# Bias additions for the merge residual and the second residual moved from VectorE to accumulating DMAs on the GpSimd queue

A Trainium2 kernel in raw Bass, reviewed for correctness before it was run.

## The reference

~~~python
import numpy as np
import jax
import jax.numpy as jnp
def _softmax(x, axis=-1):
    return jax.nn.softmax(x, axis=axis)
def _gelu(x):
    return jax.nn.gelu(x, approximate=True)
def _silu(x):
    return jax.nn.silu(x)
def _sigmoid(x):
    return jax.nn.sigmoid(x)
def _layernorm(x, axis=-1, eps=1e-05):
    m = jnp.mean(x, axis=axis, keepdims=True)
    v = jnp.var(x, axis=axis, keepdims=True)
    return (x - m) / jnp.sqrt(v + eps)
def _scatter_add(tgt, idx, src, axis=0):
    return tgt.at[idx].add(src)
def _segment_sum(src, seg, n):
    return jax.ops.segment_sum(src, seg, n)
kernel_name = 'mk_adj_resnorm_d2_adj_r2_710379'
def setup_inputs(seed: int=0):
    np.random.seed(seed)
    _w = jnp.asarray
    def _rec_inputs():
        import jax
        import jax.numpy as jnp
        _gk = jax.random.key(seed)
        x = -0.0005207 + 1.001 * jax.random.normal(jax.random.fold_in(_gk, 1), (4096, 128), jnp.float32)
        _a = jax.random.bernoulli(jax.random.fold_in(_gk, 2), 0.000488281, (4096, 4096))
        _a = jnp.logical_or(_a, jnp.swapaxes(_a, -1, -2))
        _a = jnp.logical_or(_a, jnp.eye(4096, dtype=bool))
        _af = _a.astype(jnp.float32)
        _af = _af * jax.random.uniform(jax.random.fold_in(_gk, 3), (4096, 4096), jnp.float32, 0.05, 1)
        adj = _af
        return (x, adj)
    x, adj = _rec_inputs()
    def _L0_gnn_setup():
        import jax, jax.numpy as jnp
        import numpy as np
        N = 4096
        D = 128
        L = 3
        def _cxin_conv(x, a, eps, W, b):
            ax = a @ x
            h = ax + (1.0 + eps[0]) * ax
            for i in range(L):
                h = jax.nn.relu(h @ W[i].T + b[i])
            return h
        key = jax.random.key(seed)
        ks = jax.random.split(key, 8)
        s = 1.0 / np.sqrt(D)
        return {'x1': jax.random.normal(ks[0], (N, D), jnp.float32), 'x2': jax.random.normal(ks[1], (N, D), jnp.float32), 'G1': jax.random.uniform(ks[2], (N, N), jnp.float32), 'G2': jax.random.uniform(ks[3], (N, N), jnp.float32), 'eps1': jnp.zeros((1,), jnp.float32), 'eps2': jnp.zeros((1,), jnp.float32), 'W1': jax.random.normal(ks[4], (L, D, D), jnp.float32) * s, 'b1': jnp.zeros((L, D), jnp.float32), 'W2': jax.random.normal(ks[5], (L, D, D), jnp.float32) * s, 'b2': jnp.zeros((L, D), jnp.float32), 'Wm': jax.random.normal(ks[6], (D, 2 * D), jnp.float32) * (1.0 / np.sqrt(2 * D)), 'bm': jnp.zeros((D,), jnp.float32)}
    _L0_gnn_all = _L0_gnn_setup()
    _L0_gnn_in = {k: v for k, v in _L0_gnn_all.items() if k in ('x2', 'eps1', 'eps2', 'W1', 'b1', 'W2', 'b2', 'Wm', 'bm')}
    del _L0_gnn_all
    def _L1_gnn_setup():
        import jax, jax.numpy as jnp
        import numpy as np
        N, F_IN, F_OUT = (4096, 128, 128)
        key = jax.random.key(seed)
        k1, k2, k3, k4 = jax.random.split(key, 4)
        X = jax.random.normal(k1, (N, F_IN), dtype=jnp.float32)
        A = jax.random.uniform(k2, (N, N), dtype=jnp.float32)
        W = jax.random.normal(k3, (F_OUT, F_IN), dtype=jnp.float32) * (1.0 / np.sqrt(F_IN))
        b = jax.random.normal(k4, (F_OUT,), dtype=jnp.float32) * 0.01
        return {'X': X, 'A': A, 'W': W, 'b': b}
    _L1_gnn_all = _L1_gnn_setup()
    _L1_gnn_in = {k: v for k, v in _L1_gnn_all.items() if k in ('W', 'b')}
    del _L1_gnn_all
    return {'x': x, 'adj': adj, 'L0_gnn_x2': _L0_gnn_in['x2'], 'L0_gnn_eps1': _L0_gnn_in['eps1'], 'L0_gnn_eps2': _L0_gnn_in['eps2'], 'L0_gnn_W1': _L0_gnn_in['W1'], 'L0_gnn_b1': _L0_gnn_in['b1'], 'L0_gnn_W2': _L0_gnn_in['W2'], 'L0_gnn_b2': _L0_gnn_in['b2'], 'L0_gnn_Wm': _L0_gnn_in['Wm'], 'L0_gnn_bm': _L0_gnn_in['bm'], 'L1_gnn_W': _L1_gnn_in['W'], 'L1_gnn_b': _L1_gnn_in['b']}
def reference(x, adj, L0_gnn_x2, L0_gnn_eps1, L0_gnn_eps2, L0_gnn_W1, L0_gnn_b1, L0_gnn_W2, L0_gnn_b2, L0_gnn_Wm, L0_gnn_bm, L1_gnn_W, L1_gnn_b):
    import jax
    import jax.numpy as jnp
    def _L0_gnn_ref(x1, x2, G1, G2, eps1, eps2, W1, b1, W2, b2, Wm, bm):
        import jax, jax.numpy as jnp
        import numpy as np
        N = 4096
        D = 128
        L = 3
        def _cxin_conv(x, a, eps, W, b):
            ax = a @ x
            h = ax + (1.0 + eps[0]) * ax
            for i in range(L):
                h = jax.nn.relu(h @ W[i].T + b[i])
            return h
        out1 = _cxin_conv(x1, G1, eps1, W1, b1)
        out2 = _cxin_conv(x2, G2, eps2, W2, b2)
        merged = jnp.concatenate((out1, out2), axis=1)
        return merged @ Wm.T + bm
    def _L1_gnn_ref(X, A, W, b):
        import jax, jax.numpy as jnp
        import numpy as np
        N, F_IN, F_OUT = (4096, 128, 128)
        A_hat = A + jnp.eye(A.shape[0], dtype=A.dtype)
        deg = jnp.sum(A_hat, axis=1)
        d = jnp.where(deg > 0, jax.lax.rsqrt(deg), 0.0)
        A_norm = d[:, None] * A_hat * d[None, :]
        out = A_norm @ X
        out = out @ W.T + b
        return out
    x = _layernorm(x + _L0_gnn_ref(x, L0_gnn_x2, adj, adj, L0_gnn_eps1, L0_gnn_eps2, L0_gnn_W1, L0_gnn_b1, L0_gnn_W2, L0_gnn_b2, L0_gnn_Wm, L0_gnn_bm), axis=-1)
    x = _layernorm(x + _L1_gnn_ref(x, adj, L1_gnn_W, L1_gnn_b), axis=-1)
    return x
_drawn_inputs = setup_inputs
def setup_inputs(seed=0):
    import zlib
    import numpy as np
    out = dict(_drawn_inputs(seed))
    spreads = {'L0_gnn_b1': (0.0, 0.1), 'L0_gnn_b2': (0.0, 0.1), 'L0_gnn_bm': (0.0, 0.1)}
    factors = {'L1_gnn_b': 6.937}
    for name, (base, spread) in spreads.items():
        noise = np.random.default_rng([zlib.crc32(name.encode()), seed]).standard_normal(out[name].shape)
        drawn = base * np.exp(spread * noise) if base else spread * noise
        out[name] = jnp.asarray(drawn.astype(out[name].dtype))
    for name, factor in factors.items():
        out[name] = (out[name] * factor).astype(out[name].dtype)
    return out
~~~

## The kernel before

This version passed the check below.

Parts that the change does not touch are left out, as marked.

~~~python
from contextlib import ExitStack
import concourse.bass as bass
from concourse import mybir
F32 = mybir.dt.float32
F32R = mybir.dt.float32r
ALU = mybir.AluOpType
ACT = mybir.ActivationFunctionType
P = 128
N = 4096
QUARTERS = 4
QW = N // QUARTERS
KB = QW // P
HB = KB // 2
JB = N // P
PAIRS = JB // 2
CW = 512
CH = QW // CW
M = 2 * CH
LAYERS = 3
RAW = 4
RAW2 = 4
SPLIT = 4
SPLIT2 = SPLIT + 2
LN_EPS = 1e-5
LAST = QUARTERS - 1
QUADS = tuple((0, 1, LAST * 2 + c) + tuple(m for m in range(2, JB // 4) if m != LAST * 2 + c) for c in range(CH))
HALF_UNITS = JB // CH
TW = CW // 2
TAIL = ((0, 4), (4, 6), (6, 8))
TINY = 1.1754944e-38
W1_AT = 0
W2_AT = W1_AT + LAYERS * P
WM_AT = W2_AT + LAYERS * P
WO_AT = WM_AT + 2 * P
BM_AT = WO_AT + P
BO_AT = BM_AT + P
B1_AT = BO_AT + P
B2_AT = B1_AT + LAYERS
EPS_AT = B2_AT + LAYERS
BMC_AT = EPS_AT + 2
PARAMS = BMC_AT + 1
PE_DENSE = ({3: 0, 5: 1, 8: 2}, {1: 0, 3: 1, 5: 2})
PE_MERGE = (10, 6)
DVE_SPLIT_H = {4: 1, 6: 2}
PE_PROJECT = 1
PE_WARM = 8
AHEAD_OF_PE = (SPLIT, SPLIT2)
ACT_EVACUATE = (2, 2)
ACT_RELU = ({k + SPLIT: l for k, l in PE_DENSE[0].items()}, {4: 0, 6: 1, 7: 2})
DVE_RESIDUAL = (PE_MERGE[0] + SPLIT, PE_MERGE[1] + SPLIT)
STATISTICS = (2, 2)
TB = 32
GROUPS = P // TB
DVE_AGGREGATE = tuple(k + 1 + KB // s for k, s in zip(DVE_RESIDUAL, STATISTICS))
DVE_DEGREES = (DVE_RESIDUAL[0] + 1, 13)
DVE_FACTORS = (DVE_AGGREGATE[0] + 2, 16)
ACT_NORM_LAST = 29
PE_MERGE_ACROSS = 11
ACT_MERGED = PE_MERGE_ACROSS + SPLIT
DVE_MERGED = ACT_MERGED + 1
DVE_RESIDUAL_ACROSS = 22
STATISTICS_ACROSS = 4
DVE_AGGREGATE_ACROSS = DVE_RESIDUAL_ACROSS + 1 + KB // STATISTICS_ACROSS
ACT_NORM_ACROSS = DVE_AGGREGATE_ACROSS + 3
DVE_TURN = (5, 2)
DVE_BASE = 10
DVE_BASE_LAST = 25
ACT_NORM = (22, 20)
ACT_COPY_AY = 3
DVE_MAKE_Y = (KB + 4, 2 * KB + 4, 3 * KB + 3, 23)
NORM_BLOCKS = (2, 2)
ACT_ROUND_Y = tuple(k + 1 for k in DVE_MAKE_Y)
DVE_SPLIT_Y = tuple(k + 2 for k in DVE_MAKE_Y)
DVE_SECOND_BASE = DVE_SPLIT_Y[:2] + (JB + 26, 2 * JB + 28)
AHEAD = 3
AHEAD2 = 5
DVE_RESIDUAL2 = PE_PROJECT + SPLIT2
DVE_STATISTICS2 = DVE_RESIDUAL2 + KB
ACT_SQUARES = DVE_STATISTICS2 + 1
DVE_VARIANCE2 = ACT_SQUARES + KB
DVE_SHIFT2 = DVE_VARIANCE2 + 2
ACT_NORM2 = DVE_SHIFT2 + 1
X_PIECES = [(0, 0, 2), (0, 2, 4), (0, 4, KB), (1, 0, HB), (1, HB, KB), (2, 0, KB), (3, 0, KB)]
X_PIECE_AT = {KB * q + k: i for i, (q, k, _) in enumerate(X_PIECES)}
X_PIECE_START = [2 * P * P * sum(k1 - k0 for _, k0, k1 in X_PIECES[:i]) for i in range(len(X_PIECES))]
FIRST_TILE = [(0, 0, 0), (0, 0, 2), (0, 1, 0), (0, 1, 2), (0, 0, 1), (1, 0, 0),
              (1, 1, 0), (1, 0, 1), (0, 1, 1), (1, 1, 1), (1, 0, 2), (1, 1, 2)]
SECOND_TILE = [(b, c, k) for c in range(CH) for b in range(2) for k in (0, 2)]
SECOND_TILE += [(b, c, 1) for c in range(CH) for b in range(2)]
WOVEN = 3 * KB
FIRST_ENDS = JB + KB - 1
SLOT1 = (4, 5, 0, 1, 6, 2, 3, 7)
X_AFTER = {1: 1, 3: 2, 5: 3, 8: 4, 13: 5, 20: 6}
def build(nc, a_t, head, early, x12, rows, params, scratch, scratch_merged, out):
    with ExitStack() as ctx:
        def sb(name, shape, dt=F32):
            return ctx.enter_context(nc.sbuf_tensor(name, shape, dt))
        def sem(name):
            return ctx.enter_context(nc.semaphore(name))
        x1hi = sb("x1hi", [P, QUARTERS, QW], F32R)
        x1lo = sb("x1lo", [P, QUARTERS, QW], F32R)
        with ExitStack() as first_use:
            x2s = first_use.enter_context(nc.sbuf_tensor("x2s", [P, QUARTERS, 2, QW], F32R))
            hlo = first_use.enter_context(nc.sbuf_tensor("hlo", [P, M, CW], F32R))
# ... lines 105 to 107 left out
        with ExitStack() as first_layer:
            rowsum = first_layer.enter_context(nc.sbuf_tensor("rowsum", [P, QW], F32))
            turned = first_layer.enter_context(nc.sbuf_tensor("turned", [P, QW], F32))
        alo_extra = sb("alo_extra", [P, SPLIT2 - SPLIT, QW], F32R)
        x2hi, x2lo = x2s[:, :, 0, :], x2s[:, :, 1, :]
        xn = sb("xn", [P, QUARTERS, QW])
        raw = sb("raw", [P, RAW, 2, QW])
        with ExitStack() as until_turned:
            rowsum_all = until_turned.enter_context(nc.sbuf_tensor("rowsum_all", [P, QW], F32))
        ahi_extra = [sb("ahi_extra0", [P, QW], F32R)]
        with ExitStack() as first_merges:
            wmhi = first_merges.enter_context(nc.sbuf_tensor("wmhi", [P, 2 * P], F32R))
            wmlo = first_merges.enter_context(nc.sbuf_tensor("wmlo", [P, 2 * P], F32R))
        ahi_extra.append(sb("ahi_extra1", [P, QW], F32R))
        with ExitStack() as whole:
            h = whole.enter_context(nc.sbuf_tensor("h", [P, M, CW], F32))
# ... lines 124 to 126 left out
        hhi = sb("hhi", [P, M, CW], F32R)
        xb = sb("xb", [P, KB, P])
        z = sb("z", [P, KB, P])
        whi = sb("whi", [P, WM_AT], F32R)
        wlo = sb("wlo", [P, WM_AT], F32R)
        identity = sb("identity", [P, P])
        blank = sb("blank", [P, P])
        par = sb("par", [P, PARAMS])
        partial = sb("partial", [P, QW // TB])
        regrouped = sb("regrouped", [P, GROUPS, QW // TB])
# ... lines 137 to 156 left out
        ps = [ctx.enter_context(nc.psum_tensor(f"ps{i}", [P, CW], F32)) for i in range(M)]
        pd = ctx.enter_context(nc.psum_tensor("pd", [P, M, CW], F32))
# ... lines 159 to 247 left out
        def woven(p):
            if WOVEN <= p < WOVEN + KB:
                return 1, p - WOVEN
            if WOVEN + KB <= p <= FIRST_ENDS:
                return 0, p - KB
            return divmod(p, JB)
        def raw_tile(layer, n):
            p = n // 2
            if layer == 0:
                return raw[:, p % RAW, n % 2, :]
            p = SLOT1[p % (RAW + RAW2)]
            return raw[:, p, n % 2, :] if p < RAW else raw2[:, p - RAW, n % 2, :]
        def wait_raw1(eng, q, n):
            s, turn = SLOT1[n // 2 % (RAW + RAW2)], n // 2 // (RAW + RAW2)
# ... lines 262 to 266 left out
        def unit(n):
            c, i = n // HALF_UNITS, n % HALF_UNITS
            return c, 4 * QUADS[c][i // 2] + 2 * (i % 2)
        def wait_unit(eng, n):
            s, turn = n // 2 % (RAW + RAW2), n // 2 // (RAW + RAW2)
# ... lines 272 to 275 left out
        def squares_of(n):
            c, j = unit(n)
            k = j - LAST * KB - c * KB // CH
            return [t * CW + (k + t) * P for t in range(2)] if 0 <= k < KB // CH else []
        def identities_last(n):
            return LAST * KB + sum(len(squares_of(i)) for i in range(n + 1))
        def slot(layer, q, n):
            return (q * JB + n) % SPLIT2 if layer == 1 else n % SPLIT
        def ring_hi(layer, q, n):
            i = slot(layer, q, n)
            return ahi[:, i, :] if i < SPLIT else ahi_extra[SPLIT2 - 1 - i][:, :]
        def ring_lo(layer, q, n):
            i = slot(layer, q, n)
            return alo_extra[:, i - SPLIT, :] if i >= SPLIT else alo[:, i, :]
        def used_ahead(layer, q, n):
            at = q * JB + (layer * QUARTERS * JB + n + 1)
            if layer == 1 and q * JB + n >= SPLIT:
                return at - SPLIT2 if q * JB + n >= SPLIT2 else 0
            return at - SPLIT
        def identities(q, n):
            return q * KB + min(max(n - q * KB + 1, 0), KB)
        def bias_rows(at):
            return par[:, at:at + P].rearrange("p (o d) -> p o d", o=1).to_broadcast([P, KB, P])
        def quarter(t, q):
            if isinstance(q, int):
                return t[:, q, :].rearrange("p (k d) -> p k d", d=P)
            return t[:, bass.ds(q, 1), :].rearrange("p o (k d) -> p (o k) d", d=P)
        block = ctx.enter_context(nc.Block())
        @block.sync
        def _(sp):
            def load_x(i):
                q, k0, k1 = X_PIECES[i]
# ... lines 308 to 311 left out
                place = 2 * (q % 2)
                sp.dma_start(xn[:, place:place + 2, k0 * P:k1 * P], x_piece(i)).then_inc(x_in[i], 16)
            _, k0, k1 = X_PIECES[0]
            for c in range(CH):
                sp.dma_start(raw[:, 0, 0, c * CW:(c + 1) * CW], head[c]).then_inc(half_in[c], 16)
                if c == CH - 1:
                    sp.dma_start(xn[:, 1, k0 * P:k1 * P], x_piece(0)[1]).then_inc(x2_in, 16)
            sp.dma_start(raw[:, 0, 1], early[0]).then_inc(raw_in[0], 16)
            load_x(1)
            for p in range(1, RAW):
                sp.dma_start(raw[:, p, 0], early[2 * p - 1]).then_inc(even_in[p], 16)
                sp.dma_start(raw[:, p, 1], early[2 * p]).then_inc(raw_in[p], 16)
                if p in (1, 3):
                    load_x(2 + p // 2)
                if p == 3:
                    load_x(4)
            sp.dma_start(par[:, :], params).then_inc(params_in, 16)
            def load(dst, p):
                src = a_t[p] if isinstance(p, int) else a_t[bass.ds(p, 1)].rearrange("o p t i -> (o p) t i")
                return sp.dma_start(dst, src)
            def load0(g, s):
                sp.wait_ge(raw_used, g * RAW + (s + 1 - RAW))
# ... lines 334 to 337 left out
            def spread_partial(q):
                sp.wait_ge(partial_ready, q + 1)
                sp.dma_start(scratch, partial[:, :]).then_inc(scratch_written, 16)
            def gather_partial(q):
                sp.wait_ge(scratch_written, q * 16 + 16)
                source = scratch.rearrange("(g r) b -> r g b", g=GROUPS)
                for to in range(GROUPS):
                    sp.dma_start(regrouped[to * TB:(to + 1) * TB, :, :], source).then_inc(regrouped_in, 16)
            def load_base(q):
                if not (isinstance(q, int) and q == 0):
                    sp.wait_ge(z_ready, q)
                src = rows[q] if isinstance(q, int) else rows[bass.ds(q, 1)].rearrange("o p w -> (o p) w")
                sp.dma_start(xb[:, :, :], src.rearrange("p (k d) -> p k d", d=P)).then_inc(xb_in, 16)
            def spread_merged(q):
                sp.wait_ge(merged_turned, q + 1)
                sp.dma_start(scratch_merged, turned[:, :]).then_inc(merged_spread, 16)
            def gather_merged(q):
                sp.wait_ge(merged_spread, q * 16 + 16)
# ... lines 356 to 419 left out
            for m in range(PAIRS):
# ... lines 421 to 425 left out
                for r, done in enumerate((unit_in[i], landed)):
                    sp.dma_start(dst[:, r, :].rearrange("p (t w) -> p t w", w=CW),
                                 a_t[pair + r][:, :, c * CW:(c + 1) * CW]).then_inc(done, 16)
            for g, (k0, k1) in enumerate(TAIL):
                sp.wait_ge(tail_ready[g], 1)
# ... lines 431 to 433 left out
        def _(pe):
# ... lines 435 to 503 left out
            def merge_across(q):
# ... lines 505 to 510 left out
                mm.then_inc(merge_done, 1)
            def mlp_step(q, n, plan, turned=False):
                if n in PE_DENSE[plan]:
                    if n == min(PE_DENSE[plan]):
# ... lines 515 to 611 left out
        def _(act):
# ... lines 613 to 654 left out
            def evacuate(q):
                for m in range(M):
# ... lines 657 to 660 left out
                    act.activation(h[:, m, :], ps[m][:, :], ACT.Identity,
                                   scale=gain[:, m // CH:m // CH + 1]).then_inc(h_ready, 1)
            def relu(q, l, plan, turned):
                for m in range(M):
                    wait(act, dense_done, q * (LAYERS * M) + (M * l + m + 1))
                    at = (B1_AT, B2_AT)[m // CH] + l
                    act.activation(h[:, m, :], pd[:, m, :], ACT.Relu,
                                   bias=par[:, at:at + 1]).then_inc(h_ready, 1)
                    if plan == 0 and (turned or l < LAYERS - 1):
                        round_h(q, l + 1, m)
                    if plan == 1 and l < LAYERS - 1:
                        act.activation(hhi[:, m, :], pd[:, m, :], ACT.Relu,
                                       bias=par[:, at:at + 1]).then_inc(hhi_ready, 1)
            def normalise(done, dst, ready, blocks):
                wait(act, norm_ready, done)
# ... lines 676 to 680 left out
            def merged_to_sbuf(q):
                wait(act, merge_done, q + 1)
                for c in range(CH):
                    act.activation(h[:, c, :], pd[:, c, :], ACT.Identity,
                                   bias=par[:, BMC_AT:BMC_AT + 1]).then_inc(merged_out, 1)
            def mlp_step(q, n, plan, turned=False):
                if n == ACT_EVACUATE[plan]:
                    evacuate(q)
# ... lines 689 to 705 left out
            def last_y(blocks):
# ... lines 707 to 712 left out
                if k == KB - 1:
                    i.then_inc(yt_ready, 1)
            def round_y(g):
                act.wait_ge(yt_ready, g + 1)
                act.wait_ge(block_used, (QUARTERS - 1) * JB + KB * (g + 1))
                act.activation(x1hi[:, g, :], yt[:, :, :].rearrange("p k d -> p (k d)"),
# ... lines 719 to 778 left out
            _, k0, k1 = X_PIECES[0]
            act.dma_start(xn[:, 0, k0 * P:k1 * P], x_piece(0)[0]).then_inc(x_in[0], 16)
            layer0_quarter(0, None)
            act.wait_ge(params_in, 16)
            act.wait_ge(gain_ready, 1)
            act.activation(whi[:, :], par[:, 0:WM_AT], ACT.Copy).then_inc(whi_ready, 1)
            act.activation(wmhi[:, :], par[:, WM_AT:WO_AT], ACT.Copy).then_inc(wmhi_ready, 1)
            with act.Fori(1, QUARTERS - 1) as q:
                layer0_quarter(q, q - 1)
# ... lines 788 to 802 left out
        def _(dve):
            def split_x(i, pair=(0, 1)):
                q, k0, k1 = X_PIECES[i]
                for b in pair:
                    if i == 0 and b == 0:
                        dve.wait_ge(x1_rounded, 1)
                    else:
                        dve.wait_ge(x_hi, 2 * i + b)
                    dve.tensor_tensor(x_lo_parts[b][:, q, k0 * P:k1 * P], xn[:, 2 * (q % 2) + b, k0 * P:k1 * P],
                                      as_f32(x_hi_parts[b][:, q, k0 * P:k1 * P]), ALU.subtract).then_inc(x_split, 1)
            def split_a(q, layer, n):
                if layer == 0 and n < 2 and isinstance(q, int) and q == 0:
# ... lines 815 to 819 left out
                    if n == 0:
                        split_x(0, (1,))
                    return
                wait(dve, hi_ready, q * JB + (layer * QUARTERS * JB + n + 1))
                dve.tensor_tensor(ring_lo(layer, q, n), raw_tile(layer, n),
                                  as_f32(ring_hi(layer, q, n)), ALU.subtract).then_inc(lo_ready, 1)
            def sum_rows(q, n):
                tile = raw_tile(0, n)
                if n == 1:
                    wait(dve, raw_used, q * PAIRS)
                    dve.tensor_tensor(rowsum[:, :], raw[:, 0, 0, :], tile, ALU.add).then_inc(raw_used, 1)
                elif n % 2 == 0 and n:
                    wait(dve, raw_used, q * PAIRS + n // 2)
                    dve.tensor_tensor(rowsum[:, :], rowsum[:, :], tile, ALU.add).then_inc(rowsum_step, 1)
                elif n % 2:
                    wait(dve, rowsum_step, q * (PAIRS - 1) + n // 2)
                    to = rowsum_all if n == JB - 1 else rowsum
                    dve.tensor_tensor(to[:, :], rowsum[:, :], tile, ALU.add).then_inc(raw_used, 1)
            def split_h(q, l, m, plan):
                if plan == 1:
                    wait(dve, h_ready, q * (4 * M) + (M * l + m + 1))
                wait(dve, hhi_ready, splits_ahead(q) + (M * (l - plan) + m + 1))
                dve.tensor_tensor((hlo, h_rest)[plan][:, m, :], h[:, m, :], as_f32(hhi[:, m, :]),
                                  ALU.subtract).then_inc(hlo_ready, 1)
            def residual_bias(q):
                wait(dve, xb_in, q * 16 + 16)
                dve.tensor_tensor(xb[:, :, :], xb[:, :, :], bias_rows(BM_AT), ALU.add).then_inc(xb_ready, 1)
            def residual(q):
                wait(dve, merge_done, q + 1)
                wait(dve, xb_ready, q - 1)
                wait(dve, xn_ready, q * 2)
                dve.tensor_tensor(z[:, :, :], merged, xb[:, :, :], ALU.add).then_inc(z_ready, 1)
            def turn_merged(q):
                wait(dve, merged_out, q * CH + CH)
                dve.transpose(turned[:, :], h[:, 0:CH, :].rearrange("p c w -> p (c w)")).then_inc(merged_turned, 1)
            def residual_across(q):
                wait(dve, merged_in, (q + 1) * (16 * GROUPS))
                wait(dve, xb_in, q * 16 + 16)
                wait(dve, xn_ready, q * 2)
                dve.tensor_tensor(z[:, :, :], h[:, CH:M, :].rearrange("p c (k d) -> p (c k) d", d=P), xb[:, :, :],
                                  ALU.add).then_inc(z_ready, 1)
            def turn_rowsums(q):
                wait(dve, raw_used, q * PAIRS + PAIRS)
                dve.transpose((outn if q is LAST else turned)[:, :], rowsum_all[:, :]).then_inc(turned_ready, 1)
            def add_turned(q):
                wait(dve, turned_ready, q + 1)
                lines = (outn if q is LAST else turned)[:, :].rearrange("p (b r) -> p b r", r=TB)
                dve.tensor_reduce(partial[:, :], lines,
                                  mybir.AxisListType.X, ALU.add).then_inc(partial_ready, 1)
            def degrees(q):
                wait(dve, regrouped_in, (q + 1) * (16 * GROUPS))
                dve.tensor_reduce(together[:, :], regrouped[:, :, :].rearrange("p g b -> p b g"),
                                  mybir.AxisListType.X, ALU.add).then_inc(together_ready, 1)
                wait(dve, together_ready, q + 1)
                dve.tensor_tensor(own[:, :], together[:, :], my_group[:, :], ALU.mult).then_inc(own_ready, 1)
                wait(dve, own_ready, q + 1)
                dve.tensor_reduce(degree[:, :], own[:, :].rearrange("p (k g) -> p k g", g=GROUPS),
                                  mybir.AxisListType.X, ALU.add).then_inc(degree_ready, 1)
                wait(dve, degree_ready, q + 1)
                dve.tensor_scalar(degc[:, :], degree[:, :], 1.0, TINY, ALU.add, ALU.max).then_inc(deg_ready, 1)
                dve.tensor_scalar(degpos[:, :], degree[:, :], 1.0, 0.0, ALU.add, ALU.is_gt).then_inc(deg_ready, 1)
            def degree_factors(q):
                wait(dve, degpow_ready, q + 1)
# ... lines 883 to 897 left out
            def variances(aggregated, r=slice(0, KB)):
                wait(dve, stats_ready, aggregated)
                dve.tensor_scalar(vareps[:, r], mv[:, r, 1], LN_EPS, None, ALU.add).then_inc(var_ready, 1)
            def shifts(done, r=slice(0, KB)):
                wait(dve, rstd_ready, done)
                dve.scalar_tensor_tensor(out=nshift[:, r], in0=mv[:, r, 0], scalar=-1.0, in1=rstd[:, r],
                                         op0=ALU.mult, op1=ALU.mult).then_inc(norm_ready, 1)
            def mlp_step(q, n, plan, turned=False):
                if plan == 0:
                    if n in (ACT_EVACUATE[0] + 1, ACT_EVACUATE[0] + 2):
                        for m in range(CH):
                            split_h(q, 0, CH * (n - ACT_EVACUATE[0] - 1) + m, 0)
                if plan == 0 and n in ACT_RELU[0] and (turned or ACT_RELU[0][n] < LAYERS - 1):
                    for m in range(M):
                        split_h(q, ACT_RELU[0][n] + 1, m, 0)
                if n == DVE_TURN[plan]:
                    turn_rowsums(q)
                if n == DVE_TURN[plan] + 1 - plan:
                    add_turned(q)
                if plan == 0 and not turned and n == DVE_BASE:
                    residual_bias(q)
                if turned and n == DVE_MERGED:
                    turn_merged(q)
                at, size = DVE_RESIDUAL[plan] + 1, STATISTICS[plan]
                aggregated = DVE_AGGREGATE[plan]
                if turned:
                    at, size = DVE_RESIDUAL_ACROSS + 1, STATISTICS_ACROSS
                    aggregated = DVE_AGGREGATE_ACROSS
                if n == at - 1:
                    if turned:
                        residual_across(q)
                    else:
# ... lines 930 to 948 left out
            def make_y(g):
                dve.wait_ge(xn_ready, 2 * (g + 1))
                dve.wait_ge(d_ready, g + 1)
                if g:
                    dve.wait_ge(yhi_ready, g)
                else:
                    dve.wait_ge(dense_done, (QUARTERS - 1) * LAYERS * M)
                d = dall[:, g, :].rearrange("p (k o) -> p k o", o=1).to_broadcast([P, KB, P])
                dve.tensor_tensor(yt[:, :, :], quarter(xn, g), d, ALU.mult).then_inc(yt_ready, 1)
            def split_y(g):
                dve.wait_ge(yhi_ready, g + 1)
                dve.tensor_tensor(quarter(x1lo, g), yt[:, :, :], as_f32(quarter(x1hi, g)),
                                  ALU.subtract).then_inc(y_ready, 1)
            def second_base(g):
                dve.tensor_tensor(quarter(xn, g), quarter(xn, g), bias_rows(BO_AT), ALU.add).then_inc(base_ready, 1)
            def y_step(n, quarters):
                for g in quarters:
                    if g < LAST and n == DVE_MAKE_Y[g]:
                        make_y(g)
                    if n == DVE_SPLIT_Y[g]:
                        split_y(g)
                    if g < 2 and n == DVE_SECOND_BASE[g]:
                        second_base(g)
            def add_identity(q, n):
                wait_raw1(dve, q, n)
                k = n % KB
                square = raw_tile(1, n)[:, k * P:(k + 1) * P]
                dve.tensor_tensor(square, square, identity[:, :], ALU.add).then_inc(identity_added, 1)
            def add_identities_last(n):
                wait_unit(dve, n)
                for at in squares_of(n):
                    square = raw_tile(1, n)[:, at:at + P]
                    dve.tensor_tensor(square, square, identity[:, :], ALU.add).then_inc(identity_added, 1)
            def residual2(q, k):
                if k == 0:
                    dve.wait_ge(project_done, q + 1)
                    dve.wait_ge(base_ready, q + 1)
                    dve.wait_ge(xn_ready, 2 * QUARTERS)
                    wait(dve, out_ready, q * 2)
                i = dve.scalar_tensor_tensor(out=z[:, k, :], in0=merged[:, k, :], scalar=dall[:, q, k:k + 1],
                                             in1=xn[:, q, k * P:(k + 1) * P], op0=ALU.mult, op1=ALU.add,
                                             accum_out=zsum[:, k:k + 1])
                if k == KB - 1:
                    i.then_inc(z_ready, 1)
            def finish_step(q, n):
                if 0 <= n - DVE_RESIDUAL2 < KB:
# ... lines 995 to 998 left out
                if n == DVE_VARIANCE2:
                    wait(dve, squares_ready, (q + 1) * KB)
                    dve.tensor_scalar(vareps[:, :], squares[:, :], 1.0 / P, LN_EPS,
                                      ALU.mult, ALU.add).then_inc(var_ready, 1)
                if n == DVE_SHIFT2:
                    wait(dve, rstd_ready, q + (QUARTERS + 1))
                    wait(dve, nmean_ready, q + 1)
                    dve.tensor_tensor(nshift[:, :], nmean[:, :], rstd[:, :], ALU.mult).then_inc(norm_ready, 1)
            def layer0_quarter(q, before):
                for n in range(JB):
                    if before is not None and n == (DVE_AGGREGATE[0] if q is LAST else DVE_AGGREGATE_ACROSS):
                        statistics_taken(before * KB + KB)
                    split_a(q, 0, n)
                    if before is None and n in X_AFTER:
                        split_x(X_AFTER[n])
                    sum_rows(q, n)
                    if before is not None:
                        mlp_step(before, n, 0, q is not LAST)
                    if q is QUARTERS - 1:
                        if n == DVE_BASE_LAST:
                            residual_bias(q)
                        y_step(n, range(QUARTERS - 1))
                        if n >= JB - KB:
                            add_identity(0, n + KB - JB)
            def layer1_first():
                for p in range(2 * JB):
                    split_a(p // JB, 1, p % JB)
                    if p < JB:
                        mlp_step(LAST, p, 1)
                        y_step(p, (LAST,))
                        if p in DVE_SPLIT_H:
                            for m in range(M):
                                split_h(LAST, DVE_SPLIT_H[p], m, 1)
                    finish_step(0, p - FIRST_ENDS - 1)
                    if p == DVE_SECOND_BASE[2]:
                        second_base(2)
                    if JB <= p and (p - JB + AHEAD2) // KB == 1:
                        add_identity(1, p - JB + AHEAD2)
            def layer1_quarter(q, before):
                for n in range(JB):
                    split_a(q, 1, n)
                    if before == 1:
                        finish_step(0, n + 2 * JB - FIRST_ENDS - 1)
                    finish_step(before, n)
                    if q * JB + n == DVE_SECOND_BASE[3]:
                        second_base(3)
                    if q == LAST:
                        for i in range(0 if n == 0 else n + AHEAD2, min(n + AHEAD2 + 1, JB)):
                            if squares_of(i):
                                add_identities_last(i)
                    elif (n + AHEAD2) // KB == q:
                        add_identity(q, n + AHEAD2)
            dve.memset(blank[:, :], 0.0).then_inc(blank_ready, 1)
            _, k0, k1 = X_PIECES[0]
            dve.wait_ge(x_in[0], 16)
            dve.tensor_scalar(x1hi[:, 0, k0 * P:k1 * P], xn[:, 0, k0 * P:k1 * P], 1.0, None,
                              ALU.mult).then_inc(x1_rounded, 1)
            split_x(0, (0,))
            layer0_quarter(0, None)
            dve.wait_ge(const_ready, 2 + GROUPS)
            dve.wait_ge(params_in, 16)
            dve.tensor_scalar(gain[:, :], par[:, EPS_AT:EPS_AT + 2], 1.0, 1.0, ALU.add, ALU.add).then_inc(gain_ready, 1)
            dve.wait_ge(whi_ready, 1)
            dve.tensor_tensor(wlo[:, :], par[:, 0:WM_AT], as_f32(whi[:, :]), ALU.subtract).then_inc(wlo_ready, 1)
            dve.wait_ge(wmhi_ready, 1)
            dve.tensor_tensor(wmlo[:, :], par[:, WM_AT:WO_AT], as_f32(wmhi[:, :]), ALU.subtract).then_inc(wmlo_ready, 1)
            with dve.Fori(1, QUARTERS - 1) as q:
                layer0_quarter(q, q - 1)
            layer0_quarter(QUARTERS - 1, QUARTERS - 2)
            layer1_first()
            for q in range(2, QUARTERS):
                layer1_quarter(q, q - 1)
            dve.wait_ge(base_ready, QUARTERS)
            dve.wait_ge(xn_ready, 2 * QUARTERS)
            dve.wait_ge(out_ready, LAST * 2)
            for g, (k0, k1) in enumerate(TAIL):
                if g == 2:
                    dve.wait_ge(ay_copied, LAST * CH + 3)
                    dve.wait_ge(block_used, 2 * QUARTERS * JB)
                    for k in range(k0, k1):
                        at = (k - HB) * P
                        dve.tensor_tensor(h[:, 1, at:at + P], ps[0][:, at - TW:at - TW + P], h[:, 1, at:at + P],
                                          ALU.add).then_inc(ay_added, 1)
                    shifts(2 * QUARTERS + 1, slice(*TAIL[1]))
                for k in range(k0, k1):
                    if k == k0 or g == 2:
                        dve.wait_ge(project_done, LAST + 1 + g + (k - k0))
                    i = dve.scalar_tensor_tensor(out=z[:, k, :], in0=merged_last(k), scalar=dall[:, LAST, k:k + 1],
                                                 in1=xn[:, LAST, k * P:(k + 1) * P], op0=ALU.mult, op1=ALU.add)
                i.then_inc(z_ready, 1)
                dve.wait_ge(z_ready, QUARTERS + LAST + 1 + g)
# ... lines 1090 to 1098 left out
            for k in range(*TAIL[2]):
                i = dve.tensor_scalar(outn[:, k * P:(k + 1) * P], z[:, k, :], mv[:, k, 0:1], rstd[:, k:k + 1],
                                      ALU.subtract, ALU.mult)
            i.then_inc(tail_ready[2], 1)
        @block.gpsimd
        def _(pool):
            def degree_power(q):
                wait(pool, deg_ready, q * 2 + 2)
                pool.tensor_tensor(degpow[:, :], degc[:, :], halves[:, :], ALU.pow).then_inc(degpow_ready, 1)
            def norm_power(done, r=slice(0, KB)):
                wait(pool, var_ready, done)
                pool.tensor_tensor(rstd[:, r], vareps[:, r], halves[:, r], ALU.pow).then_inc(rstd_ready, 1)
            pool.memset(identity[:, :], 0.0).then_inc(const_step, 1)
            pool.wait_ge(const_step, 1)
            pool.affine_select(out=identity[:, :], in_=identity[:, :], compare_op=ALU.not_equal, fill=1.0,
                               base=0, pattern=[[-1, P]], channel_multiplier=1).then_inc(warm_ready, 1)
            pool.wait_ge(warm_ready, 1)
            pool.memset(halves[:, :], -0.5).then_inc(const_ready, 2)
            pool.memset(my_group[:, :], 0.0).then_inc(const_step, 1)
            pool.wait_ge(const_step, 2)
            of_group = my_group[:, :].rearrange("p (k g) -> p k g", g=GROUPS)
            for g in range(GROUPS):
                pool.memset(of_group[g * TB:(g + 1) * TB, :, g], 1.0).then_inc(const_ready, 1)
            pool.wait_ge(const_ready, 2 + GROUPS)
            with pool.Fori(0, QUARTERS - 1) as q:
                degree_power(q)
                norm_power(q + 1)
            degree_power(QUARTERS - 1)
            norm_power(QUARTERS)
            for q in range(QUARTERS - 1):
                norm_power(q + QUARTERS + 1)
            for g, (k0, k1) in enumerate(TAIL):
                norm_power(2 * QUARTERS + g, slice(k0, k1))
_OUT = (N, P)
def kernel(**inputs):
    import numpy as np
    import concourse.bacc as bacc
    from concourse.bass_utils import run_bass_kernel_spmd
    x = {k: np.asarray(v) for k, v in inputs.items()}
    a = x["adj"].reshape(QUARTERS, P, KB, QUARTERS, P, KB // 2, 2)
    a_t = np.ascontiguousarray(a.transpose(0, 3, 5, 4, 6, 2, 1)).reshape(QUARTERS * PAIRS, P, 2, QW)
    def layers(w):
        return w.transpose(2, 0, 1).reshape(P, LAYERS * P)
    rows = lambda v: np.broadcast_to(v.reshape(1, -1), (P, v.size))
    params = np.ascontiguousarray(np.concatenate([
        layers(x["L0_gnn_W1"]), layers(x["L0_gnn_W2"]),
        x["L0_gnn_Wm"].reshape(P, 2, P).transpose(2, 1, 0).reshape(P, 2 * P),
        x["L1_gnn_W"].T, rows(x["L0_gnn_bm"]), rows(x["L1_gnn_b"]),
        x["L0_gnn_b1"].T, x["L0_gnn_b2"].T, rows(x["L0_gnn_eps1"]), rows(x["L0_gnn_eps2"]),
        x["L0_gnn_bm"].reshape(P, 1),
    ], axis=1))
    head = np.ascontiguousarray(a_t[0][:, 0].reshape(P, CH, CW).transpose(1, 0, 2))
    early = np.ascontiguousarray(a_t[:RAW].transpose(0, 2, 1, 3).reshape(2 * RAW, P, QW)[1:])
    x12 = np.stack([x["x"].reshape(QUARTERS, P, QW), x["L0_gnn_x2"].reshape(QUARTERS, P, QW)], axis=2)
    arrays = {
        "a_t": a_t,
        "head": head,
        "early": early,
        "x12": np.concatenate([(x12[q].transpose(1, 0, 2) if i == 0 else x12[q])[:, :, k0 * P:k1 * P].reshape(-1)
                               for i, (q, k0, k1) in enumerate(X_PIECES)]),
        "rows": np.ascontiguousarray(x["x"].reshape(QUARTERS, P, QW)),
        "params": params,
    }
    nc = bacc.Bacc("TRN2", target_bir_lowering=False, num_devices=1)
    aps = [nc.dram_tensor(k, v.shape, F32, kind="ExternalInput").ap() for k, v in arrays.items()]
    scratch = nc.dram_tensor("scratch", (P, QW // TB), F32).ap()
    out = nc.dram_tensor("out", (QUARTERS, P, QW), F32, kind="ExternalOutput").ap()
    scratch_merged = nc.dram_tensor("scratch_merged", (P, QW), F32).ap()
    build(nc, *aps, scratch, scratch_merged, out)
    r = run_bass_kernel_spmd(nc, [arrays], core_ids=[0])
    return r.results[0]["out"].reshape(_OUT)
~~~

## The change

The change takes six wide additions off VectorE: the merge bias added to `xb` for the last two quarters, and the output bias added to `xn` for all four quarters. Each becomes a GpSimd DMA with `accum_op=ALU.add` from a pre-tiled DRAM array, `bias_merge` or `bias_out`, landing in place. `xb_ready` and `base_ready` now count DMA completions in steps of 16. The two broadcast bias blocks leave `params`, and the GpSimd program is partly unrolled so that the DMAs sit between its power operations.

~~~diff
--- before.py
+++ after.py
@@ -31,11 +31,9 @@
 W1_AT = 0
 W2_AT = W1_AT + LAYERS * P
 WM_AT = W2_AT + LAYERS * P
 WO_AT = WM_AT + 2 * P
-BM_AT = WO_AT + P
-BO_AT = BM_AT + P
-B1_AT = BO_AT + P
+B1_AT = WO_AT + P
 B2_AT = B1_AT + LAYERS
 EPS_AT = B2_AT + LAYERS
 BMC_AT = EPS_AT + 2
 PARAMS = BMC_AT + 1
@@ -62,17 +60,14 @@
 STATISTICS_ACROSS = 4
 DVE_AGGREGATE_ACROSS = DVE_RESIDUAL_ACROSS + 1 + KB // STATISTICS_ACROSS
 ACT_NORM_ACROSS = DVE_AGGREGATE_ACROSS + 3
 DVE_TURN = (5, 2)
-DVE_BASE = 10
-DVE_BASE_LAST = 25
 ACT_NORM = (22, 20)
 ACT_COPY_AY = 3
 DVE_MAKE_Y = (KB + 4, 2 * KB + 4, 3 * KB + 3, 23)
 NORM_BLOCKS = (2, 2)
 ACT_ROUND_Y = tuple(k + 1 for k in DVE_MAKE_Y)
 DVE_SPLIT_Y = tuple(k + 2 for k in DVE_MAKE_Y)
-DVE_SECOND_BASE = DVE_SPLIT_Y[:2] + (JB + 26, 2 * JB + 28)
 AHEAD = 3
 AHEAD2 = 5
 DVE_RESIDUAL2 = PE_PROJECT + SPLIT2
 DVE_STATISTICS2 = DVE_RESIDUAL2 + KB
@@ -90,9 +85,9 @@
 WOVEN = 3 * KB
 FIRST_ENDS = JB + KB - 1
 SLOT1 = (4, 5, 0, 1, 6, 2, 3, 7)
 X_AFTER = {1: 1, 3: 2, 5: 3, 8: 4, 13: 5, 20: 6}
-def build(nc, a_t, head, early, x12, rows, params, scratch, scratch_merged, out):
+def build(nc, a_t, head, early, x12, rows, bias_merge, bias_out, params, scratch, scratch_merged, out):
     with ExitStack() as ctx:
         def sb(name, shape, dt=F32):
             return ctx.enter_context(nc.sbuf_tensor(name, shape, dt))
         def sem(name):
@@ -293,10 +288,8 @@
                 return at - SPLIT2 if q * JB + n >= SPLIT2 else 0
             return at - SPLIT
         def identities(q, n):
             return q * KB + min(max(n - q * KB + 1, 0), KB)
-        def bias_rows(at):
-            return par[:, at:at + P].rearrange("p (o d) -> p o d", o=1).to_broadcast([P, KB, P])
         def quarter(t, q):
             if isinstance(q, int):
                 return t[:, q, :].rearrange("p (k d) -> p k d", d=P)
             return t[:, bass.ds(q, 1), :].rearrange("p o (k d) -> p (o k) d", d=P)
@@ -840,14 +833,11 @@
                     wait(dve, h_ready, q * (4 * M) + (M * l + m + 1))
                 wait(dve, hhi_ready, splits_ahead(q) + (M * (l - plan) + m + 1))
                 dve.tensor_tensor((hlo, h_rest)[plan][:, m, :], h[:, m, :], as_f32(hhi[:, m, :]),
                                   ALU.subtract).then_inc(hlo_ready, 1)
-            def residual_bias(q):
-                wait(dve, xb_in, q * 16 + 16)
-                dve.tensor_tensor(xb[:, :, :], xb[:, :, :], bias_rows(BM_AT), ALU.add).then_inc(xb_ready, 1)
             def residual(q):
                 wait(dve, merge_done, q + 1)
-                wait(dve, xb_ready, q - 1)
+                dve.wait_ge(xb_ready, 16 * (q - 1))
                 wait(dve, xn_ready, q * 2)
                 dve.tensor_tensor(z[:, :, :], merged, xb[:, :, :], ALU.add).then_inc(z_ready, 1)
             def turn_merged(q):
                 wait(dve, merged_out, q * CH + CH)
@@ -913,10 +903,8 @@
                 if n == DVE_TURN[plan]:
                     turn_rowsums(q)
                 if n == DVE_TURN[plan] + 1 - plan:
                     add_turned(q)
-                if plan == 0 and not turned and n == DVE_BASE:
-                    residual_bias(q)
                 if turned and n == DVE_MERGED:
                     turn_merged(q)
                 at, size = DVE_RESIDUAL[plan] + 1, STATISTICS[plan]
                 aggregated = DVE_AGGREGATE[plan]
@@ -958,18 +946,14 @@
             def split_y(g):
                 dve.wait_ge(yhi_ready, g + 1)
                 dve.tensor_tensor(quarter(x1lo, g), yt[:, :, :], as_f32(quarter(x1hi, g)),
                                   ALU.subtract).then_inc(y_ready, 1)
-            def second_base(g):
-                dve.tensor_tensor(quarter(xn, g), quarter(xn, g), bias_rows(BO_AT), ALU.add).then_inc(base_ready, 1)
             def y_step(n, quarters):
                 for g in quarters:
                     if g < LAST and n == DVE_MAKE_Y[g]:
                         make_y(g)
                     if n == DVE_SPLIT_Y[g]:
                         split_y(g)
-                    if g < 2 and n == DVE_SECOND_BASE[g]:
-                        second_base(g)
             def add_identity(q, n):
                 wait_raw1(dve, q, n)
                 k = n % KB
                 square = raw_tile(1, n)[:, k * P:(k + 1) * P]
@@ -981,9 +965,9 @@
                     dve.tensor_tensor(square, square, identity[:, :], ALU.add).then_inc(identity_added, 1)
             def residual2(q, k):
                 if k == 0:
                     dve.wait_ge(project_done, q + 1)
-                    dve.wait_ge(base_ready, q + 1)
+                    dve.wait_ge(base_ready, 16 * (q + 1))
                     dve.wait_ge(xn_ready, 2 * QUARTERS)
                     wait(dve, out_ready, q * 2)
                 i = dve.scalar_tensor_tensor(out=z[:, k, :], in0=merged[:, k, :], scalar=dall[:, q, k:k + 1],
                                              in1=xn[:, q, k * P:(k + 1) * P], op0=ALU.mult, op1=ALU.add,
@@ -1014,10 +998,8 @@
                     sum_rows(q, n)
                     if before is not None:
                         mlp_step(before, n, 0, q is not LAST)
                     if q is QUARTERS - 1:
-                        if n == DVE_BASE_LAST:
-                            residual_bias(q)
                         y_step(n, range(QUARTERS - 1))
                         if n >= JB - KB:
                             add_identity(0, n + KB - JB)
             def layer1_first():
@@ -1029,20 +1011,16 @@
                         if p in DVE_SPLIT_H:
                             for m in range(M):
                                 split_h(LAST, DVE_SPLIT_H[p], m, 1)
                     finish_step(0, p - FIRST_ENDS - 1)
-                    if p == DVE_SECOND_BASE[2]:
-                        second_base(2)
                     if JB <= p and (p - JB + AHEAD2) // KB == 1:
                         add_identity(1, p - JB + AHEAD2)
             def layer1_quarter(q, before):
                 for n in range(JB):
                     split_a(q, 1, n)
                     if before == 1:
                         finish_step(0, n + 2 * JB - FIRST_ENDS - 1)
                     finish_step(before, n)
-                    if q * JB + n == DVE_SECOND_BASE[3]:
-                        second_base(3)
                     if q == LAST:
                         for i in range(0 if n == 0 else n + AHEAD2, min(n + AHEAD2 + 1, JB)):
                             if squares_of(i):
                                 add_identities_last(i)
@@ -1067,9 +1045,9 @@
             layer0_quarter(QUARTERS - 1, QUARTERS - 2)
             layer1_first()
             for q in range(2, QUARTERS):
                 layer1_quarter(q, q - 1)
-            dve.wait_ge(base_ready, QUARTERS)
+            dve.wait_ge(base_ready, 16 * QUARTERS)
             dve.wait_ge(xn_ready, 2 * QUARTERS)
             dve.wait_ge(out_ready, LAST * 2)
             for g, (k0, k1) in enumerate(TAIL):
                 if g == 2:
@@ -1104,8 +1082,18 @@
         def _(pool):
             def degree_power(q):
                 wait(pool, deg_ready, q * 2 + 2)
                 pool.tensor_tensor(degpow[:, :], degc[:, :], halves[:, :], ALU.pow).then_inc(degpow_ready, 1)
+            def add_merge_bias(q):
+                pool.wait_ge(xb_in, 16 * q + 16)
+                pool.dma_start(xb[:, :, :].rearrange("p k d -> p (k d)"), bias_merge,
+                               accum_op=ALU.add).then_inc(xb_ready, 16)
+            def add_out_bias(g):
+                if g < LAST:
+                    pool.wait_ge(yt_ready, g + 1)
+                else:
+                    pool.wait_ge(xn_ready, 2 * QUARTERS)
+                pool.dma_start(xn[:, g, :], bias_out, accum_op=ALU.add).then_inc(base_ready, 16)
             def norm_power(done, r=slice(0, KB)):
                 wait(pool, var_ready, done)
                 pool.tensor_tensor(rstd[:, r], vareps[:, r], halves[:, r], ALU.pow).then_inc(rstd_ready, 1)
             pool.memset(identity[:, :], 0.0).then_inc(const_step, 1)
@@ -1119,13 +1107,20 @@
             of_group = my_group[:, :].rearrange("p (k g) -> p k g", g=GROUPS)
             for g in range(GROUPS):
                 pool.memset(of_group[g * TB:(g + 1) * TB, :, g], 1.0).then_inc(const_ready, 1)
             pool.wait_ge(const_ready, 2 + GROUPS)
-            with pool.Fori(0, QUARTERS - 1) as q:
+            with pool.Fori(0, LAST - 1) as q:
                 degree_power(q)
                 norm_power(q + 1)
-            degree_power(QUARTERS - 1)
+            add_merge_bias(LAST - 1)
+            degree_power(LAST - 1)
+            norm_power(LAST)
+            add_merge_bias(LAST)
+            for g in range(LAST):
+                add_out_bias(g)
+            degree_power(LAST)
             norm_power(QUARTERS)
+            add_out_bias(LAST)
             for q in range(QUARTERS - 1):
                 norm_power(q + QUARTERS + 1)
             for g, (k0, k1) in enumerate(TAIL):
                 norm_power(2 * QUARTERS + g, slice(k0, k1))
@@ -1142,9 +1137,9 @@
     rows = lambda v: np.broadcast_to(v.reshape(1, -1), (P, v.size))
     params = np.ascontiguousarray(np.concatenate([
         layers(x["L0_gnn_W1"]), layers(x["L0_gnn_W2"]),
         x["L0_gnn_Wm"].reshape(P, 2, P).transpose(2, 1, 0).reshape(P, 2 * P),
-        x["L1_gnn_W"].T, rows(x["L0_gnn_bm"]), rows(x["L1_gnn_b"]),
+        x["L1_gnn_W"].T,
         x["L0_gnn_b1"].T, x["L0_gnn_b2"].T, rows(x["L0_gnn_eps1"]), rows(x["L0_gnn_eps2"]),
         x["L0_gnn_bm"].reshape(P, 1),
     ], axis=1))
     head = np.ascontiguousarray(a_t[0][:, 0].reshape(P, CH, CW).transpose(1, 0, 2))
@@ -1156,8 +1151,10 @@
         "early": early,
         "x12": np.concatenate([(x12[q].transpose(1, 0, 2) if i == 0 else x12[q])[:, :, k0 * P:k1 * P].reshape(-1)
                                for i, (q, k0, k1) in enumerate(X_PIECES)]),
         "rows": np.ascontiguousarray(x["x"].reshape(QUARTERS, P, QW)),
+        "bias_merge": np.tile(x["L0_gnn_bm"].reshape(1, -1), (P, KB)),
+        "bias_out": np.tile(x["L1_gnn_b"].reshape(1, -1), (P, KB)),
         "params": params,
     }
     nc = bacc.Bacc("TRN2", target_bir_lowering=False, num_devices=1)
     aps = [nc.dram_tensor(k, v.shape, F32, kind="ExternalInput").ap() for k, v in arrays.items()]
~~~

## The check

The check is the build for the chip, then a run in the instruction-level simulator with its race detector on. The run must end, and the outputs must be finite and agree with the reference within bounds. The ways it can end:

A. it passes
B. a data race: two accesses to the same memory (SBUF, PSUM or DRAM) that nothing orders, a PSUM bank conflict among them
C. a semaphore race: a wait that different increments can meet, or an increment or clear that is not ordered with a wait and can change what the wait sees
D. deadlock or hang: instructions wait on each other for ever, whether the build finds the cycle, the simulator stops, or the run times out
E. NaN or inf turns up in an output or on the way
F. wrong values: finite, but they differ from the reference by more than the check allows
G. a read of memory that was never written or still holds another tile's data, or an access out of bounds
H. the build refuses the kernel: no space, an operand or instruction that the hardware rules do not allow, or a check of the builder such as low-precision accumulation
I. the chip stops the program with an error

## The review, before the run

**Parameter layout.** Removing `BM_AT` and `BO_AT` moves `B1_AT` to `WO_AT + P`. The host list drops the same two blocks, and `BMC_AT` still points at the last column. The visible users of `bias_rows` are all removed. Safe.

**Shapes and numerics.** `np.tile(..., (P, KB))` gives [128, 1024] fp32. That matches `xb` flattened and `xn[:, g, :]`, with the same bias repeated per block. There is no cast, and accumulation is issued from GpSimd, the only queue allowed to do it. The arithmetic remains an fp32 add.

**`xb`.**
- `add_merge_bias(2)` waits `xb_in` at 48 and `add_merge_bias(3)` waits at 64. `load_base(q)` waits `z_ready` at q, so these loads are serial.
- `residual(2)` waits `xb_ready` at 16 and raises `z_ready` to 3, which releases `load_base(3)` and then the second bias DMA. `residual(3)` waits at 32.
- The two `xb_ready` increments are therefore fully ordered, and no write overlaps a read.

**`xn` write after read.**
- For g < 3 the DMA waits `yt_ready` at g + 1, which `make_y(g)` raises after reading `xn`.
- For g = 3 it waits `xn_ready` at 8 instead. `last_y` is not shown. `ACT_ROUND_Y[3]` is 24 while `ACT_NORM_LAST` is 29, so the last y is apparently built from `z` before `xn` is written. `residual2` also waits `xn_ready` at 8 before overwriting `z`, which agrees. Probably safe.

**GpSimd order.**
- `Fori(0, LAST - 1)` covers q = 0 and 1. Quarters 2 and 3 are unrolled with the same thresholds, `norm_power(3)` and `norm_power(4)`.
- The wait for `yt_ready` at 3 needs `make_y(2)` at n = 27 of the last layer-0 quarter. Its factors come from `degree_power(2)` and `norm_power(3)`, both earlier on GpSimd.
- `degree_power(3)` is not needed until layer 1.
- `xb_in` at 48 and 64 was formerly awaited by VectorE at n = 10 and n = 25, so SP must reach those loads by then. No cycle found.

**`base_ready`: the place that deserves the least trust.**
- Formerly four in-order VectorE increments of 1. Now four DMAs add 16 each to one semaphore.
- `for g in range(LAST): add_out_bias(g)` issues DMAs 0, 1 and 2 separated only by `yt_ready` waits. `add_out_bias(LAST)` follows after `xn_ready`. None of these waits covers an earlier bias DMA's completion, and no `make_y` waits on `base_ready`.
- GpSimd passes `norm_power(3)` at roughly n = 20, when `yt_ready` is already about 2. DMAs 0 and 1 can then go out back to back.
- `residual2(0, 0)` waits `base_ready` at 16 and reads `xn[:, 0]`. That 16 can come from DMA 0, from DMA 1, or from a mix of their per-engine increments. The waits at 32 and 48 have the same fault; only the tail's 64 requires all four.
- The Trainium skill's DMA page says that completion through one queue is not ordered, and that two in-flight DMAs sharing a semaphore can satisfy a wait early. It advises one semaphore per in-flight slot.
- The rest of the kernel follows that: `x_in[i]`, `half_in[c]`, `even_in[p]` and `raw_in[p]` are separate, and the four `regrouped_in` DMAs are awaited only as a full group.
- Values would probably be right in simulated time, because the reads come near p = 47 of layer 1. A detector judging order rather than time has grounds to object. If it treats one queue as completing in order, the kernel passes.

**Space.** `par` shrinks by 1 KiB per partition and no SBUF tensor is added.

A 30%, B 10%, C 48%, D 3%, E 1%, F 2%, G 1%, H 4%, I 1%

Forecast: C

## The result

The version failed with a semaphore race.

~~~text
SemaphoreRace: DVE (I-5457) waits for semaphore $177 base_ready >= 16, which can be met by Pool (I-5796) (incremented it to 16) and also by Pool (I-5806) (incremented it to 64): on hardware the wait may pass after either.
~~~

## The repair

A later version passed the same check. Against the failing version:

~~~diff
--- before.py
+++ after.py
@@ -202,19 +202,19 @@
         var_ready = sem("var_ready")
         rstd_ready = sem("rstd_ready")
         norm_ready = sem("norm_ready")
         xn_ready = sem("xn_ready")
         degpow_ready = sem("degpow_ready")
         d_ready = sem("d_ready")
         yt_ready = sem("yt_ready")
         y_scales_ready = sem("y_scales_ready")
         yhi_ready = sem("yhi_ready")
-        base_ready = sem("base_ready")
+        base_in = [sem(f"base_in{g}") for g in range(QUARTERS)]
         y_ready = sem("y_ready")
         identity_added = sem("identity_added")
         ay_done = sem("ay_done")
         ay_copied = sem("ay_copied")
         project_done = sem("project_done")
         out_ready = sem("out_ready")
         out_written = sem("out_written")
         tail_ready = [sem(f"tail_ready{g}") for g in range(len(TAIL))]
         tail_written = sem("tail_written")
@@ -960,19 +960,19 @@
                 dve.tensor_tensor(square, square, identity[:, :], ALU.add).then_inc(identity_added, 1)
             def add_identities_last(n):
                 wait_unit(dve, n)
                 for at in squares_of(n):
                     square = raw_tile(1, n)[:, at:at + P]
                     dve.tensor_tensor(square, square, identity[:, :], ALU.add).then_inc(identity_added, 1)
             def residual2(q, k):
                 if k == 0:
                     dve.wait_ge(project_done, q + 1)
-                    dve.wait_ge(base_ready, 16 * (q + 1))
+                    dve.wait_ge(base_in[q], 16)
                     dve.wait_ge(xn_ready, 2 * QUARTERS)
                     wait(dve, out_ready, q * 2)
                 i = dve.scalar_tensor_tensor(out=z[:, k, :], in0=merged[:, k, :], scalar=dall[:, q, k:k + 1],
                                              in1=xn[:, q, k * P:(k + 1) * P], op0=ALU.mult, op1=ALU.add,
                                              accum_out=zsum[:, k:k + 1])
                 if k == KB - 1:
                     i.then_inc(z_ready, 1)
             def finish_step(q, n):
                 if 0 <= n - DVE_RESIDUAL2 < KB:
@@ -1040,19 +1040,19 @@
             dve.tensor_tensor(wlo[:, :], par[:, 0:WM_AT], as_f32(whi[:, :]), ALU.subtract).then_inc(wlo_ready, 1)
             dve.wait_ge(wmhi_ready, 1)
             dve.tensor_tensor(wmlo[:, :], par[:, WM_AT:WO_AT], as_f32(wmhi[:, :]), ALU.subtract).then_inc(wmlo_ready, 1)
             with dve.Fori(1, QUARTERS - 1) as q:
                 layer0_quarter(q, q - 1)
             layer0_quarter(QUARTERS - 1, QUARTERS - 2)
             layer1_first()
             for q in range(2, QUARTERS):
                 layer1_quarter(q, q - 1)
-            dve.wait_ge(base_ready, 16 * QUARTERS)
+            dve.wait_ge(base_in[LAST], 16)
             dve.wait_ge(xn_ready, 2 * QUARTERS)
             dve.wait_ge(out_ready, LAST * 2)
             for g, (k0, k1) in enumerate(TAIL):
                 if g == 2:
                     dve.wait_ge(ay_copied, LAST * CH + 3)
                     dve.wait_ge(block_used, 2 * QUARTERS * JB)
                     for k in range(k0, k1):
                         at = (k - HB) * P
                         dve.tensor_tensor(h[:, 1, at:at + P], ps[0][:, at - TW:at - TW + P], h[:, 1, at:at + P],
@@ -1086,19 +1086,19 @@
             def add_merge_bias(q):
                 pool.wait_ge(xb_in, 16 * q + 16)
                 pool.dma_start(xb[:, :, :].rearrange("p k d -> p (k d)"), bias_merge,
                                accum_op=ALU.add).then_inc(xb_ready, 16)
             def add_out_bias(g):
                 if g < LAST:
                     pool.wait_ge(yt_ready, g + 1)
                 else:
                     pool.wait_ge(xn_ready, 2 * QUARTERS)
-                pool.dma_start(xn[:, g, :], bias_out, accum_op=ALU.add).then_inc(base_ready, 16)
+                pool.dma_start(xn[:, g, :], bias_out, accum_op=ALU.add).then_inc(base_in[g], 16)
             def norm_power(done, r=slice(0, KB)):
                 wait(pool, var_ready, done)
                 pool.tensor_tensor(rstd[:, r], vareps[:, r], halves[:, r], ALU.pow).then_inc(rstd_ready, 1)
             pool.memset(identity[:, :], 0.0).then_inc(const_step, 1)
             pool.wait_ge(const_step, 1)
             pool.affine_select(out=identity[:, :], in_=identity[:, :], compare_op=ALU.not_equal, fill=1.0,
                                base=0, pattern=[[-1, P]], channel_multiplier=1).then_inc(warm_ready, 1)
             pool.wait_ge(warm_ready, 1)
             pool.memset(halves[:, :], -0.5).then_inc(const_ready, 2)
~~~

## Why

The four output-bias DMAs all raise one semaphore. `add_out_bias(g)` ends in `pool.dma_start(xn[:, g, :], bias_out, accum_op=ALU.add).then_inc(base_ready, 16)`, and `residual2` waits `dve.wait_ge(base_ready, 16 * (q + 1))`. That wait takes a count of 16 to mean "quarter 0 has its bias". The count holds no such meaning unless the first DMA's whole increment arrives before any part of a later one.

**The waiter.** Only two lines wait on `base_ready`. The tail waits for `16 * QUARTERS`, which is 64. A threshold of 16 therefore comes from `residual2(0, 0)`. It runs where `p - FIRST_ENDS - 1 == DVE_RESIDUAL2`. With `FIRST_ENDS` = 39 and `DVE_RESIDUAL2` = 1 + 6 = 7, that is p = 47 in `layer1_first`.

**The increments.** GpSimd issues quarters 0, 1 and 2 after `yt_ready` reaches 1, 2 and 3. It then runs `degree_power(LAST)` and `norm_power(QUARTERS)`, waits for `xn_ready` at 8, and issues quarter 3. No GpSimd line waits on `base_ready`. The `make_y` calls and the last quarter's `shifts` belong to DVE steps before p = 47, and none of the lines shown for them waits on `base_ready` either. Nothing shown makes quarter 3's DMA wait until quarter 0's has landed, or until DVE has passed its wait at 16. All four can be outstanding at that wait.

The tool's report fits this. In its run one Pool instruction took the count to 16 and another took it to 64. With four increments of 16, the second is the fourth completion, in issue order `add_out_bias(LAST)`. On hardware the wait may pass after either.

The earlier kernel had no such gap. `second_base` was a VectorE instruction adding 1, on the engine that also waits, so increments and waits stood in one program order.

**The repair.** `base_in = [sem(f"base_in{g}") for g in range(QUARTERS)]` gives each DMA its own semaphore. `then_inc(base_in[g], 16)` and `dve.wait_ge(base_in[q], 16)` then match one DMA with the wait for the quarter it writes. A value of 16 can only mean that this DMA is complete. That cures the fault rather than hiding it.

The tail's change to `dve.wait_ge(base_in[LAST], 16)` follows from the split. The old threshold of 64 needed every increment and was sound by itself. The new one covers the only `xn` quarter that the tail lines shown read, and the three `residual2` waits cover the others.

`xb_ready` is also shared by two DMAs. The repair left it alone and the check passed. There `residual(2)` waits at 16 and raises `z_ready`. That releases `load_base(3)`, whose `xb_in` lets the second DMA go, so the two are ordered.

**Not settled.** The report names one wait. By the same reasoning the waits at 32 and 48 are ambiguous too, but no run shows that. Nor is it shown why the report names the increment to 64 rather than the one to 32. Waiting for each DMA on GpSimd before issuing the next should also order them (not run).

## On a chip

It could do harm on a chip: `residual2` could read an `xn` quarter before its bias had fully landed and give finite wrong values. This rests on the Trainium skill's DMA page, which says that a later DMA's per-engine increments can fill an earlier DMA's count and reports stale reads on trn2 from that in one test program. No run here shows it for this kernel, and quarter 0's DMA may be issued long before its wait, so how often it would strike is unknown.

## The review in hindsight

The forecast was right and for the right cause. The deciding step was to ask what separates the four DMAs: "None of these waits covers an earlier bias DMA's completion, and no `make_y` waits on `base_ready`." Setting that beside the wait at 16 in `residual2(0, 0)` gave the semaphore and the wait that the tool named. Clearing `xb_ready` by following `z_ready` into `load_base(3)` was also right, since the repair left that semaphore shared and the check passed.

The example given is true but narrow: "That 16 can come from DMA 0, from DMA 1, or from a mix of their per-engine increments." The tool named the increment to 64. Reading `add_out_bias(LAST)` against p = 47 would have shown that the fourth DMA can also be out before DVE reaches its first wait. The rough timing of `norm_power(3)` was not needed for that.

## What to carry to other kernels

When in-order engine instructions that count on one semaphore become DMAs, rescaling the thresholds by 16 is not enough by itself, because DMAs need not complete in issue order and a later one's increments can fill an earlier one's count. For every wait below the final total, find the line that keeps a later DMA from being issued before the earlier one has completed. If there is none, give each DMA in flight its own semaphore, as the passing version does. Here `xb_ready` stayed shared and the check passed: its second DMA is issued only after the consumer has passed the first wait.
